# A change to a kernel

A Trainium2 kernel in Tile. Each change is traced through the code before it is run; then its result is given, and at the end why.

## The inputs

From the reference program:

~~~python
kernel_name = 'mk_sandwich_d2_jaxref_r8_7ec8b8'
~~~

The reference program's inputs, by name, type and shape:

~~~text
L0_attn_x: float32 [16, 256, 128]
L0_attn_in_proj_w: float32 [128, 512]
L0_attn_conv_w: float32 [256, 4]
L0_attn_conv_b: float32 [256]
L0_attn_x_proj_w: float32 [256, 40]
L0_attn_dt_proj_w: float32 [8, 256]
L0_attn_dt_proj_b: float32 [256]
L0_attn_A_log: float32 [256, 16]
L0_attn_D_param: float32 [256]
L0_attn_out_proj_w: float32 [256, 128]
L0_ffn_wq: float32 [128, 128]
L0_ffn_bq: float32 [128]
L0_ffn_wk: float32 [128, 128]
L0_ffn_bk: float32 [128]
L0_ffn_wv: float32 [128, 128]
L0_ffn_bv: float32 [128]
L0_ffn_wo: float32 [128, 128]
L0_ffn_bo: float32 [128]
L0_ffn_ln1_g: float32 [128]
L0_ffn_ln1_b: float32 [128]
L0_ffn_ln2_g: float32 [128]
L0_ffn_ln2_b: float32 [128]
L0_ffn_wr: float32 [128, 8]
L0_ffn_w1: float32 [8, 128, 512]
L0_ffn_b1: float32 [8, 512]
L0_ffn_w2: float32 [8, 512, 128]
L0_ffn_b2: float32 [8, 128]
L1_attn_W_qkv: float32 [128, 384]
L1_attn_b_qkv: float32 [384]
L1_attn_W_out: float32 [128, 128]
L1_attn_b_out: float32 [128]
L1_ffn_wqkv: float32 [2, 128, 1536]
L1_ffn_q_scale: float32 [2, 64]
L1_ffn_k_scale: float32 [2, 64]
L1_ffn_wo: float32 [2, 512, 128]
L1_ffn_ln_g: float32 [2, 128]
L1_ffn_ln_b: float32 [2, 128]
L1_ffn_w1: float32 [2, 128, 682]
L1_ffn_b1: float32 [2, 682]
L1_ffn_w2: float32 [2, 341, 128]
L1_ffn_b2: float32 [2, 128]
~~~

## The kernel

This version passes the check below. Parts that the changes do not touch are left out, as marked.

~~~python
from contextlib import ExitStack
import numpy as np
import concourse.bass as bass
import concourse.tile as tile
from concourse import mybir
from concourse._compat import with_exitstack
F32 = mybir.dt.float32
F32R = mybir.dt.float32r
BF16 = mybir.dt.bfloat16
I32 = mybir.dt.int32
AF = mybir.ActivationFunctionType
ALU = mybir.AluOpType
AX = mybir.AxisListType
PSUM = bass.MemoryType.PSUM
EPS = 1e-5
def host_constants():
    c = {}
    p = np.arange(128)
    sel8 = np.zeros((128, 8, 128), np.float32)
    for gi in range(8):
        for col in range(128):
            sel8[:, gi, col] = ((p % 64) // 8 == gi) & ((p % 8) == col // 16)
    c["c_sel8"] = sel8
    selT = np.zeros((128, 4, 32), np.float32)
    for j in range(4):
        selT[p, j, j * 8 + p // 16] = 1.0
    c["c_selT"] = selT
    c["c_ident"] = np.eye(128, dtype=np.float32)
    c["c_iota8"] = np.tile(np.arange(8, dtype=np.float32), (128, 1))
    sc0 = np.ones((128, 16, 5), np.float32)
    sc0[:, :, 0] = 0.0
    c["c_scan0"] = sc0
    c["c_off2"] = np.tile(np.array([[1, -1], [0, 1023]], np.float32), (128, 1, 1))
    sB = np.zeros((128, 2, 128), np.float32)
    for i in range(2):
        for col in range(128):
            sB[8 + 16 * i + col % 16, i, col] = sB[72 + 16 * i + col % 16, i, col] = 1.0
    c["c_selB"] = sB
    c["c_bd4"] = np.where((p[:, None] % 32) // 8 == np.arange(32)[None, :] // 8, 0.0, -1e30).astype(np.float32)
    o2 = np.zeros((128, 32), np.float32)
    o2[0:64, 0] = o2[64:128, 1] = 1.0
    c["c_ones2"] = o2
    c["c_zero"] = np.zeros((128, 256), np.float32)
    c["c_slot"] = (p[:, None] + 128 * np.arange(8)[None, :]).astype(np.float32)
    c["c_tri"] = np.triu(np.ones((128, 128), np.float32), 1)
    c["c_bd"] = (p[:, None] // 8 == np.arange(16)[None, :]).astype(np.float32)
    lm = np.full((128, 384), -1e30, np.float32)
    q, k = np.arange(128)[:, None], np.arange(256)[None, :]
    def ok(qi):
        win = qi // 64
        return (k <= qi) & (qi <= k + 64) & (k // 64 <= win) & (k // 64 >= win - 1)
# ... lines 52 to 54 left out
    c["c_lmask2"] = np.ascontiguousarray(lm2)
    f = np.float32
    half = np.arange(0, 64, 2, dtype=f)
    inv = (f(1.0) / np.power(f(10000.0), half / f(64))).astype(f)
    tt = np.arange(256, dtype=f)
    fr = tt[:, None] * inv[None, :]
    fr = np.concatenate([fr, fr], axis=-1)
    base = (half + f(0.4 * 64)) / f(1.4 * 64)
    sc = np.power(base[None, :], ((tt - f(128)) / f(32))[:, None])
    sc = np.concatenate([sc, sc], axis=-1)
    sg = np.where(np.arange(64) < 32, f(-1), f(1))[None, :]
    cos, sin = np.cos(fr), np.sin(fr) * sg
    rot = np.stack([cos * sc, sin * sc, cos / sc, sin / sc], axis=1).astype(f)
    rt = np.tile(rot.reshape(256, 2, 2, 64).transpose(3, 1, 2, 0), (2, 1, 1, 1))
    c["c_rotT"] = np.ascontiguousarray(rt)
# ... lines 70 to 77 left out
def sandwich_kernel(ctx, tc, t, stages=(1, 2, 3, 4, 5), NU=8):
    nc = tc.nc
    V, A, G, T, S = nc.vector, nc.scalar, nc.gpsimd, nc.tensor, nc.sync
    C = 1024
    per = ctx.enter_context(tc.tile_pool(name="per", bufs=1))
    dram = ctx.enter_context(tc.tile_pool(name="dram", bufs=1, space=bass.MemoryType.DRAM))
    def ldc(pool, name, shape, src, eng=None):
        x = pool.tile(shape, F32, tag=name, name=name)
        (eng or S).dma_start(x, src)
        return x
    def column(pool, name, src):
        return ldc(pool, name, [128, 1], src.rearrange("(p o) -> p o", o=1))
    A.preload_act_table_set("natural_log_exp_and_others")
    X = per.tile([128, 32, 128], F32, tag="X", name="X")
# ... lines 92 to 95 left out
    LG = per.tile([128, 32, 8], F32, tag="LG", name="LG")
    IX = per.tile([128, 32, 2], F32, tag="IX", name="IX")
    LC = per.tile([128, 32, 2], F32, tag="LC", name="LC")
    MX = per.tile([128, 32, 2], F32, tag="MX", name="MX")
    iot = ldc(per, "iot", [128, 8], t["c_iota8"])
    cnt16 = per.tile([128, 16], F32, tag="cnt16", name="cnt16")
    V.memset(cnt16, 0.0)
    x2d = dram.tile([128, 32, 128], F32, tag="x2d", name="x2d")
    bufs = [dram.tile([8 * C, 128], F32, tag=f"buf{j}", name=f"buf{j}") for j in range(2)]
    ybuf = dram.tile([8 * C, 128], F32, tag="ybuf", name="ybuf")
    scat = []
    def rsqrt_eps(pool, var, n, tag, clip=False, shape=None):
        ve = pool.tile([128, n], F32, tag=tag + "ve", name=tag + "ve")
        if clip:
            vv = ve.rearrange("p (a b c d) -> p a b c d", b=shape[1], c=shape[2], d=shape[3]) if shape else ve
            V.tensor_scalar(vv, var, 1e-24, None, ALU.max)
        else:
            V.tensor_scalar(ve, var, EPS, None, ALU.add)
        y = pool.tile([128, n], F32, tag=tag + "y", name=tag + "y")
        A.activation(y, ve, AF.Ln)
        A.activation(y, y, AF.Exp, scale=-0.5)
        q = pool.tile([128, n], F32, tag=tag + "q", name=tag + "q")
        V.tensor_tensor(q, y, y, ALU.mult)
        V.scalar_tensor_tensor(q, q, -0.5, ve, ALU.mult, ALU.mult)
        r = pool.tile([128, n], F32, tag=tag + "r", name=tag + "r")
        V.scalar_tensor_tensor(r, q, 1.5, y, ALU.add, ALU.mult)
        return r
    def row_stats(pool, srcs, tag):
        n = len(srcs)
        st = pool.tile([128, n, 6], F32, tag=tag + "st", name=tag + "st")
        mv = pool.tile([128, n, 2], F32, tag=tag + "mv", name=tag + "mv")
        for i, s in enumerate(srcs):
            V.bn_stats(st[:, i, :], s)
            V.bn_aggr(mv[:, i, :], st[:, i, :])
        return mv
    def scale_shift(pool, mv, r, n, tag):
        s = pool.tile([128, n], F32, tag=tag + "ss", name=tag + "ss")
        V.scalar_tensor_tensor(s, mv[:, :, 0], -1.0, r, ALU.mult, ALU.mult)
        return s
    def ln_coeffs(pool, srcs, tag):
        mv = row_stats(pool, srcs, tag)
        r = rsqrt_eps(pool, mv[:, :, 1], len(srcs), tag)
        return r, scale_shift(pool, mv, r, len(srcs), tag), mv
    def g_affine(out, in_, scale, shift):
        G.tensor_scalar(out, in_, scale, shift, ALU.mult, ALU.add)
    def transposes(dst, srcs):
        for i, s in enumerate(srcs):
            T.transpose(dst[:, 128 * i:128 * i + 128], s, ident)
    def pipeline(parts):
        steps = sorted(((a + (b - a) * i / n, k) for k, (a, b, n, _) in enumerate(parts) for i in range(n)))
        for _, k in steps:
            next(parts[k][3], None)
        for p in parts:
            assert next(p[3], "end") == "end"
    def phase1():
        with ExitStack() as pc:
            w = pc.enter_context(tc.tile_pool(name="mw", bufs=1))
            psg = pc.enter_context(tc.tile_pool(name="psg", bufs=2, space=PSUM))
            psy = pc.enter_context(tc.tile_pool(name="psy", bufs=1, space=PSUM))
            psm = pc.enter_context(tc.tile_pool(name="psm", bufs=1, space=PSUM))
            pss = pc.enter_context(tc.tile_pool(name="pss", bufs=2, space=PSUM))
            psa = pc.enter_context(tc.tile_pool(name="psa", bufs=2, space=PSUM))
            def ld(name, shape, src, eng=None):
                return ldc(w, name, shape, src, eng)
            def wt(name, shape, dt=F32):
                return w.tile(shape, dt, tag=name, name=name)
            setup = tc.tile_pool(name="mset", bufs=1)
# ... lines 163 to 175 left out
            sel8f = ldc(sp, "sel8f", [128, 8, 128], t["c_sel8"], A)
            sel8 = wt("sel8", [128, 8, 128], F32R)
            V.tensor_copy(sel8, sel8f)
            wc = sp.tile([128, 4, 256], F32, tag="wc", name="wc")
            for k in range(4):
                V.tensor_tensor(wc[:, k, :], inw[:, 0:256], cwb[:, :, k], ALU.mult)
            def split(name, shape, src):
                hi, lo = wt(name + "h", shape, F32R), wt(name + "l", shape, F32R)
                A.copy(hi, src)
                V.tensor_tensor(lo, src, hi, ALU.subtract)
                return hi, lo
            wcs = split("wc", [128, 4, 256], wc)
            wzs = split("wz", [128, 256], inw[:, 256:512])
            dtws = split("dtw", [128, 256], dtw)
            selBf = ldc(sp, "selBf", [128, 2, 128], t["c_selB"])
            selB = wt("selB", [128, 2, 128], F32R)
            V.tensor_copy(selB, selBf)
            zf = ldc(sp, "zf", [128, 256], t["c_zero"])
            pjs = []
            for i in range(2):
                d = wt(f"pj{i}", [128, 512], F32R)
                for q in range(2):
                    V.tensor_copy(d[:, 256 * q:256 * q + 256], zf)
                pjs.append(d)
            pa = psm.tile([128, 512], F32, tag="m", name="pa")
            T.transpose(pa[:, 0:32], alog, ident[0:32, 0:32])
            aneg = wt("aneg", [128, 32])
            A.activation(aneg, pa[:, 0:32], AF.Exp)
            V.tensor_scalar(aneg, aneg, -1.0, None, ALU.mult)
            das = []
            for i in range(3):
                d = wt(f"da{i}", [128, 2, 256])
                G.memset(d, 0.0)
                das.append(d)
            xT, xL = (wt(nm, [128, 2, 259], F32R) for nm in ("xT", "xL"))
            for d in (xT, xL):
                V.tensor_copy(d[:, :, 0:3], zf[:, 0:6].rearrange("p (b t) -> p b t", b=2))
            aw = {nm: ld("aw" + nm, [128, 128], t["L0_ffn_w" + nm], A) for nm in "qkvo"}
            l1g, l1b = column(w, "l1g", t["L0_ffn_ln1_g"]), column(w, "l1b", t["L0_ffn_ln1_b"])
            l2g, l2b = column(w, "l2g", t["L0_ffn_ln2_g"]), column(w, "l2b", t["L0_ffn_ln2_b"])
            bcol = {nm: column(w, "ab" + nm, t["L0_ffn_b" + nm]) for nm in "qkv"}
            bo_bc = ld("bo_bc", [128, 128], t["L0_ffn_bo"].partition_broadcast(128))
            wr = ld("wr", [128, 8], t["L0_ffn_wr"])
            SC = 8 ** -0.5
            pb = psm.tile([128, 512], F32, tag="m", name="pb")
            for i, nm in enumerate("qkv"):
                T.matmul(pb[:, i:i + 1], aw[nm], l1b, start=True, stop=True)
            for i, nm in enumerate("qkv"):
                V.tensor_tensor(bcol[nm], bcol[nm], pb[:, i:i + 1], ALU.add)
            V.tensor_scalar(bcol["q"], bcol["q"], SC, None, ALU.mult)
            V.tensor_scalar(aw["q"], aw["q"], l1g, SC, ALU.mult, ALU.mult)
            V.tensor_scalar(aw["k"], aw["k"], l1g, None, ALU.mult)
            V.tensor_scalar(aw["v"], aw["v"], l1g, None, ALU.mult)
            onesf = wt("onesf", [128, 128])
            V.memset(onesf, 1.0)
            bvx, l2x = sp.tile([128, 128], F32, tag="bvx", name="bvx"), sp.tile([128, 128], F32, tag="l2x", name="l2x")
            V.tensor_scalar(bvx, onesf, bcol["v"], None, ALU.mult)
            V.tensor_scalar(l2x, onesf, l2b, None, ALU.mult)
            pb2 = psa.tile([128, 512], F32, tag="a", name="pb2")
            T.matmul(pb2[:, 0:128], bvx, aw["o"], start=True, stop=True)
            T.matmul(pb2[:, 128:136], l2x, wr, start=True, stop=True)
            V.tensor_tensor(bo_bc, bo_bc, pb2[:, 0:128], ALU.add)
            br_bc = wt("br_bc", [128, 8])
            V.tensor_copy(br_bc, pb2[:, 128:136])
            V.tensor_scalar(wr, wr, l2g, None, ALU.mult)
            Q4fs, K4fs = [], []
            for i in range(2):
                for lst, nm, val in ((Q4fs, "Q4f", 0.0), (K4fs, "K4f", 1.0)):
                    d = wt(f"{nm}{i}", [128, 4, 256])
                    G.memset(d, val)
                    lst.append(d)
            VXs = []
            for i in range(3):
                vx = wt(f"VX{i}", [128, 2, 16, 32])
                G.memset(vx, 0.0)
                G.memset(vx[:, :, :, 8:9], 1.0)
                VXs.append(vx)
            tri = ld("tri", [128, 128], t["c_tri"])
            sc0 = ld("sc0", [128, 16, 5], t["c_scan0"])
            off2 = ld("off2", [128, 2, 2], t["c_off2"])
            zt = wt("zt", [128, 1, 128])
            G.memset(zt, 0.0)
            for b in bufs:
                for q in range(8):
                    S.dma_start(b[C * q:C * q + C, :].rearrange("(p i) d -> p i d", p=128), zt.to_broadcast([128, 8, 128]))
            setup.__exit__(None, None, None)
            fk = pc.enter_context(tc.tile_pool(name="fk", bufs=2))
            ak = pc.enter_context(tc.tile_pool(name="ak", bufs=2))
            sm = pc.enter_context(tc.tile_pool(name="sm", bufs=2))
            nda = [0]
            def ft(name, shape=None, dt=F32, bufs=3):
                return fk.tile(shape or [128, 512], dt, tag="ftmp" if dt == F32 else "ftmpr", bufs=bufs, name=name)
            fronts = {}
            def front(u):
# ... lines 270 to 274 left out
                pT = psm.tile([128, 512], F32, tag="m", name="pT")
                transposes(pT, [xn[:, i, :] for i in range(4)])
                pTb = pT.rearrange("p (b t) -> p b t", b=2)
                A.copy(xT[:, :, 3:259], pTb)
                V.tensor_tensor(xL[:, :, 3:259], pTb, xT[:, :, 3:259], ALU.subtract)
                yield
                xz = fk.tile([128, 4, 512], F32, tag="xz", name="xz")
                for c in range(4):
                    px = psm.tile([128, 2, 256], F32, tag="m", name="px")
                    cs = slice(128 * (c % 2), 128 * (c % 2) + 128)
                    taps = [(wcs, k, slice(k, k + 256)) for k in range(4)] if c < 2 else [(wzs, None, slice(3, 259))]
                    mms = []
                    for (wh, wl), k, ts in taps:
                        wh, wl = (x[:, cs] if k is None else x[:, k, cs] for x in (wh, wl))
                        mms += [(wh, xT[:, :, ts]), (wh, xL[:, :, ts]), (wl, xT[:, :, ts])]
                    for n, (a, b) in enumerate(mms):
                        T.matmul(px, a, b, start=(n == 0), stop=(n == len(mms) - 1))
                    if c < 2:
                        A.activation(xz[:, c, :], px.rearrange("p b t -> p (b t)"), AF.Identity, bias=convb[:, c:c + 1])
                    else:
                        A.copy(xz[:, c, :], px.rearrange("p b t -> p (b t)"))
                    yield
                A.activation(xz, xz, AF.Silu)
                tc.keep_in_program_order(A.preload_act_table_set("natural_log_exp_and_others"))
                pd = psm.tile([128, 512], F32, tag="m", name="pd")
# ... lines 300 to 302 left out
                A.copy(pj[0:40], pd[0:40])
                V.tensor_tensor(pj[64:104], pd[0:40], pj[0:40], ALU.subtract)
                yield
                rep = []
                for i, nm in enumerate("BC"):
                    pb = psm.tile([128, 512], F32, tag="m", name="pb" + nm)
                    T.matmul(pb, selB[:, i, :], pj, start=True, stop=True)
                    rp = fk.tile([128, 512], F32, tag="rep" + nm, name="rep" + nm)
                    A.copy(rp, pb)
                    rep.append(rp)
                    yield
                stk = {}
                for dc in range(2):
                    pe = psm.tile([128, 512], F32, tag="m", name="pe")
                    for n, x in enumerate(dtws):
                        T.matmul(pe, x[:, 128 * dc:128 * dc + 128], pj, start=(n == 0), stop=(n == 1))
                    b = dtb[:, dc:dc + 1]
                    e1, dt = ft("e1"), ft("dt")
                    A.activation(e1, pe, AF.Abs, bias=b)
                    A.activation(dt, pe, AF.Relu, bias=b)
                    A.activation(e1, e1, AF.Exp, scale=-1.0)
                    A.activation(e1, e1, AF.Ln, bias=1.0)
                    G.tensor_tensor(dt, dt, e1, ALU.add)
                    du = ft("du")
                    G.tensor_tensor(du, dt, xz[:, dc, :], ALU.mult)
                    for nm, src in (("t", dt), ("u", du)):
                        for h in range(2):
                            k = fk.tile([128, 512], F32R, tag=f"st{nm}{h}", bufs=2, name=f"st{nm}{h}")
                            r0 = slice(64 * h, 64 * h + 64)
                            A.copy(k[64 * h:64 * h + 64], src[r0])
                            if h == 0:
                                V.tensor_tensor(k[64:128], src[r0], k[0:64], ALU.subtract)
                            else:
                                V.tensor_tensor(k[0:64], src[r0], k[64:128], ALU.subtract)
                            stk[nm, dc, h] = k
                        yield
                fronts[u] = xz, rep, stk
            def loop(u):
                xz, rep, stk = fronts.pop(u)
                Xu = X[:, 4 * u:4 * u + 4, :]
                yg = fk.tile([128, 2, 512], F32, tag="yg", bufs=1, name="yg")
                for dc in range(2):
                    py = psy.tile([128, 512], F32, tag="y", name="py")
                    for j in range(4):
                        hcs = []
                        for ct in range(4):
                            gl = ct * 4 + j
                            g, half, gi = dc * 16 + gl, gl // 8, gl % 8
                            p1 = psg.tile([128, 2, 256], F32, tag="g", name="p1")
# ... lines 352 to 355 left out
                            p2 = psg.tile([128, 512], F32, tag="g", name="p2")
                            T.matmul(p2, sel8[:, gi, :], stk["u", dc, half], start=True, stop=True)
                            hh = fk.tile([128, 512], F32, tag="h", bufs=5, name="hh")
                            V.tensor_tensor(hh, p2, rep[0], ALU.mult)
                            V.tensor_tensor_scan(hh, da.rearrange("p b t -> p (b t)"), hh, 0.0, ALU.mult, ALU.add)
                            G.tensor_tensor(hh, hh, rep[1], ALU.mult)
                            hcs.append(hh)
                            yield
                        for ct in range(4):
# ... lines 365 to 367 left out
                po = psy.tile([128, 4, 128], F32, tag="y", name="po")
# ... lines 369 to 372 left out
                lno = fk.tile([128, 4, 128], F32, tag="h", bufs=5, name="lno")
                for i in range(4):
                    V.tensor_scalar(lno[:, i, :], po[:, i, :], mv[:, i, 0:1], r[:, i:i + 1], ALU.subtract, ALU.mult)
                G.tensor_tensor(Xu, Xu, lno, ALU.add)
            def at(name, shape=None, tag=None, dt=F32, bufs=2):
                return ak.tile(shape or [128, 256], dt, tag=tag or name, bufs=bufs, name=name)
            def pa(name, shape):
                return psa.tile(shape, F32, tag="a", name=name)
            heads = {}
            def attn_qkv(b):
                Q4f, K4f = Q4fs[b % 2], K4fs[b % 2]
                Xb = X[:, 2 * b:2 * b + 2, :]
                r, s, mv = ln_coeffs(sm, [Xb[:, i, :] for i in range(2)], "c")
                v2 = sm.tile([128, 2], F32, tag="v2", name="v2")
                V.tensor_tensor(v2, mv[:, :, 1], r, ALU.mult)
                V.tensor_tensor(v2, v2, r, ALU.mult)
                r1 = rsqrt_eps(sm, v2, 2, "d")
                rr = sm.tile([128, 2, 2], F32, tag="rr", name="rr")
                V.tensor_tensor(rr[:, 0, :], r, r1, ALU.mult)
                V.tensor_tensor(rr[:, 1, :], s, r1, ALU.mult)
                rs = sm.tile([128, 2, 2], F32, tag="rs1", bufs=5, name="rs1")
                V.tensor_copy(rs[:, 0, :], r)
                V.tensor_copy(rs[:, 1, :], s)
                hn = at("hn", [128, 2, 128], "atmp")
                for i in range(2):
                    A.activation(hn[:, i, :], Xb[:, i, :], AF.Identity, scale=rr[:, 0, i:i + 1], bias=rr[:, 1, i:i + 1])
                ph = pa("ph", [128, 256])
                transposes(ph, [hn[:, i, :] for i in range(2)])
                hT = at("hT", None, "atmp")
                A.copy(hT, ph)
                yield
                VX = VXs[b % 3]
                pq = pa("pq", [128, 2, 256])
                xq = at("xq", [128, 2, 256], "xq", bufs=1)
                for i, nm in enumerate("qk"):
                    T.matmul(pq[:, i, :], aw[nm], hT, start=True, stop=True)
                for i, nm in enumerate("qk"):
                    A.activation(xq[:, i, :], pq[:, i, :], AF.Identity, bias=bcol[nm])
                yield
                hi = at("hi", [128, 2, 256], "qhi", F32R, 1)
                lo = at("lo", [128, 2, 256], "qlo", F32R, 1)
                V.tensor_copy(hi, xq)
                V.tensor_tensor(lo, xq, hi, ALU.subtract)
                K4 = at("K4", [128, 4, 256], "K4", F32R, 3)
                Q4 = at("Q4", [128, 4, 256], "Q4", F32R)
                for i, (nm, f, d) in enumerate((("q", Q4f, Q4), ("k", K4f, K4))):
                    sd = dram.tile([16, 3, 8, 256], F32, tag="sd" + nm, bufs=2, name="sd" + nm)
                    for j, x in enumerate((hi, lo, hi) if i == 0 else (hi, hi, lo)):
                        S.dma_start(sd[:, j], x[:, i, :].bitcast(F32))
                    for r_ in range(4):
                        S.dma_start(f[32 * r_:32 * r_ + 24], sd.rearrange("(g r) j d t -> r (j d) g t", r=4)[r_])
                    G.tensor_scalar(d, f, 1.0, 0.0, ALU.mult, ALU.add)
                    yield
                pv = pa("pv", [128, 2, 128])
                for i in range(2):
                    T.matmul(pv[:, i, :], hT[:, 128 * i:128 * i + 128], aw["v"], start=True, stop=True)
                A.copy(VX[:, :, :, 0:8], pv.rearrange("p i (h d) -> p i h d", h=16))
                heads[b] = Q4, K4, rs
            def attn_max(b):
                Q4, K4, rs = heads[b]
                Q4f = Q4fs[b % 2]
                nmx = sm.tile([128, 2, 4, 4], F32, tag="nmx", name="nmx")
                for i in range(2):
                    for r_ in range(4):
                        for g in (0, 2):
                            pS = pss.tile([128, 2, 256], F32, tag="s", name="pS")
                            for k in range(2):
                                T.matmul(pS[:, k, :], Q4[32 * r_:32 * r_ + 24, g + k, 128 * i:128 * i + 128], K4[32 * r_:32 * r_ + 24, g + k, :], start=True, stop=True)
                            V.tensor_reduce(nmx[:, i, g:g + 2, r_], pS, AX.X, ALU.max, negate=True)
                            yield
                nm2 = sm.tile([128, 2, 16, 2], F32R, tag="nm2", name="nm2")
                nmf = nmx.rearrange("p i g r -> p i (g r)")
                V.tensor_copy(nm2[:, :, :, 0], nmf)
                V.tensor_tensor(nm2[:, :, :, 1], nmf, nm2[:, :, :, 0], ALU.subtract)
                pm = pa("pm", [32, 256])
                transposes(pm, [nm2[:, i].rearrange("p h j -> p (h j)").bitcast(F32) for i in range(2)])
                mT = at("mT", [32, 256], "atmp")
                A.copy(mT, pm)
                md = dram.tile([16, 2, 256], F32, tag="md", bufs=2, name="md")
                S.dma_start(md.rearrange("h j t -> (h j) t"), mT)
                for r_ in range(4):
                    S.dma_start(Q4f[32 * r_ + 24:32 * r_ + 26], md.rearrange("(g r) j t -> r j g t", r=4)[r_])
                Q4b = at("Q4b", [128, 4, 256], dt=F32R)
                G.tensor_scalar(Q4b, Q4f, 1.0, 0.0, ALU.mult, ALU.add)
                heads[b] = Q4b, K4, rs
            def attn_out(b, H2s):
                ho = 2 * (b % 2)
                if ho == 0:
                    H2s[b // 2] = ak.tile([128, 4, 128], F32, tag="H2", name="H2")
                H2 = H2s[b // 2]
                Q4b, K4, rs = heads.pop(b)
                VX = VXs[b % 3]
                ogs = [at("og", [128, 2, 256]) for _ in range(2)]
                for g in range(4):
                    po = pa("po", [128, 256])
                    es = []
                    for r_ in range(4):
                        pS = pss.tile([128, 2, 256], F32, tag="s", name="pST")
                        for kt in range(2):
                            T.matmul(pS[:, kt, :], K4[32 * r_:32 * r_ + 26, g, 128 * kt:128 * kt + 128], Q4b[32 * r_:32 * r_ + 26, g, :], start=True, stop=True)
                        e = ak.tile([128, 2, 256], F32, tag="E", bufs=5, name="E")
                        A.activation(e, pS, AF.Exp)
                        es.append(e)
                        yield
                    for kt in range(2):
                        for r_ in range(4):
                            T.matmul(po[32 * r_:32 * r_ + 32, :], VX[:, kt, 4 * g + r_, :], es[r_][:, kt, :], start=(kt == 0), stop=(kt == 1))
                    A.copy(ogs[g // 2][:, g % 2, :], po)
                    yield
                o = at("o", [128, 2, 16, 8], "otmp")
                for i in range(2):
                    pt = pa("pt", [128, 16, 32])
                    for g in range(4):
                        T.transpose(pt[:, 4 * g:4 * g + 4, :].rearrange("p r k -> p (r k)"), ogs[g // 2][:, g % 2, 128 * i:128 * i + 128], ident)
                    rc = sm.tile([128, 16], F32, tag="rc", name="rc")
                    V.reciprocal(rc, pt[:, :, 8])
                    V.tensor_tensor(o[:, i], pt[:, :, 0:8], rc[:, :, None].to_broadcast([128, 16, 8]), ALU.mult)
                pt2 = pa("pt2", [128, 256])
                transposes(pt2, [o[:, i].rearrange("p h d -> p (h d)") for i in range(2)])
                oT = at("oT", None, "otmp")
                A.copy(oT, pt2)
                yield
                xnb = at("xnb", [128, 2, 128], bufs=1)
                for i in range(2):
                    g_affine(xnb[:, i, :], X[:, 2 * b + i, :], rs[:, 0, i:i + 1], rs[:, 1, i:i + 1])
                G.tensor_tensor(xnb, xnb, bo_bc[:, None, :].to_broadcast([128, 2, 128]), ALU.add)
                pw = pa("pw", [128, 2, 128])
                for i in range(2):
                    T.matmul(pw[:, i, :], oT[:, 128 * i:128 * i + 128], aw["o"], start=True, stop=True)
                X2 = at("X2", [128, 2, 128], "otmp")
                V.tensor_tensor(X2, pw, xnb, ALU.add)
                S.dma_start(x2d[:, 2 * b:2 * b + 2, :], X2)
                yield
                r, s, _ = ln_coeffs(sm, [X2[:, i, :] for i in range(2)], "e")
                for i in range(2):
                    g_affine(H2[:, ho + i, :], X2[:, i, :], r[:, i:i + 1], s[:, i:i + 1])
                p3 = pa("p3", [128, 256])
                transposes(p3, [H2[:, ho + i, :] for i in range(2)])
                h2T = at("h2T", None, "otmp")
                A.copy(h2T, p3)
                pl = pa("pl", [128, 2, 8])
                for i in range(2):
                    T.matmul(pl[:, i, :], h2T[:, 128 * i:128 * i + 128], wr, start=True, stop=True)
                V.tensor_tensor(LG[:, 2 * b:2 * b + 2, :], pl, br_bc[:, None, :].to_broadcast([128, 2, 8]), ALU.add)
            def route(u, H2s):
                H2 = H2s.pop(u)
                us = slice(4 * u, 4 * u + 4)
                io = iot[:, None, :].to_broadcast([128, 4, 8])
                oh = sm.tile([128, 4, 2, 8], F32, tag="oh", name="oh")
                lg = LG[:, us, :]
                for j in range(2):
                    mx, ix = MX[:, us, j], IX[:, us, j]
                    V.tensor_reduce(mx, lg, AX.X, ALU.max)
                    q = sm.tile([128, 4, 8], F32, tag="rq", name="rq")
                    V.tensor_tensor(q, lg, mx[:, :, None].to_broadcast([128, 4, 8]), ALU.is_equal)
                    V.scalar_tensor_tensor(q, q, -8.0, io, ALU.mult, ALU.add)
                    V.tensor_reduce(ix, q, AX.X, ALU.min)
                    V.tensor_tensor(oh[:, :, j, :], q, ix[:, :, None].to_broadcast([128, 4, 8]), ALU.is_equal)
                    if j == 0:
                        lg = sm.tile([128, 4, 8], F32, tag="lg2", name="lg2")
# ... lines 533 to 536 left out
                pp = psa.tile([128, 2, 4, 16], F32, tag="a", name="pp")
                T.matmul(pp[:, 0].rearrange("p i e -> p (i e)"), tri, ohf, start=True, stop=True)
                T.matmul(pp[:, 1].rearrange("p i e -> p (i e)"), onesf, ohf, start=True, stop=True)
                arr = sm.tile([128, 16, 5], F32, tag="arr", name="arr")
                V.tensor_copy(arr[:, :, 0], cnt16)
                V.tensor_copy(arr[:, :, 1:5], pp[:, 1].rearrange("p i e -> p e i"))
                inc = sm.tile([128, 16, 5], F32, tag="inc", name="inc")
                V.tensor_tensor_scan(inc.rearrange("p e i -> p (e i)"), sc0.rearrange("p e i -> p (e i)"), arr.rearrange("p e i -> p (e i)"), 0.0, ALU.mult, ALU.add)
                V.tensor_copy(cnt16, inc[:, :, 4])
                loc = sm.tile([128, 4, 16], F32, tag="loc", name="loc")
# ... lines 547 to 549 left out
                v = sm.tile([128, 4, 2], F32, tag="rv", name="rv")
                V.tensor_scalar(v, lcs, float(C), -65536.0, ALU.is_lt, ALU.mult)
                sl = sm.tile([128, 4, 2], F32, tag="rs", name="rs")
                V.tensor_tensor(sl, lcs, off2[:, 0:1, :].to_broadcast([128, 4, 2]), ALU.mult)
                V.tensor_tensor(sl, sl, off2[:, 1:2, :].to_broadcast([128, 4, 2]), ALU.add)
                V.scalar_tensor_tensor(sl, ixs, float(C), sl, ALU.mult, ALU.add)
                si = sm.tile([128, 4, 2], I32, tag="si", bufs=3, name="si")
                V.scalar_tensor_tensor(si, v, 65536.0, sl, ALU.add, ALU.add)
                for i in range(4):
                    for j in range(2):
                        ins = G.indirect_dma_start(bufs[j][:], bass.IndirectOffsetOnAxis(ap=si[:, i, j:j + 1], axis=0), H2[:, i, :], None, bounds_check=8 * C - 1, oob_is_err=False)
                        for k in scat:
                            tc.declare_no_dep(ins.ins, k.ins, reason="distinct rows")
                        scat.append(ins)
                yield
            parts, H2 = [], {}
            AT = 3.01
            for u in range(NU):
                if 1 in stages:
                    parts.append((2 * u + -2, 2 * u + 0, 14, front(u)))
                    parts.append((2 * u, 2 * u + 2, 34, loop(u)))
                if 2 in stages:
                    for b in (2 * u, 2 * u + 1):
                        at_ = b + AT
                        parts.append((at_ + -1, at_ + -1 + 1, 5, attn_qkv(b)))
                        parts.append((at_ + 0, at_ + 0 + 1, 18, attn_max(b)))
                        parts.append((at_ + 1.5, at_ + 1.5 + 1.1, 25, attn_out(b, H2)))
                    parts.append((at_ + 1.5 + 1.2, at_ + 1.5 + 1.3, 2, route(u, H2)))
            pipeline(parts)
    def phase2():
        with ExitStack() as pc:
            w = pc.enter_context(tc.tile_pool(name="ew", bufs=1))
            wk = pc.enter_context(tc.tile_pool(name="ek", bufs=2))
            sm = pc.enter_context(tc.tile_pool(name="es", bufs=1))
            psm = pc.enter_context(tc.tile_pool(name="epsm", bufs=4, space=PSUM))
            psh = pc.enter_context(tc.tile_pool(name="epsh", bufs=4, space=PSUM))
            def s3(name, shape=None, dt=F32):
                return sm.tile(shape or [128, 32, 8], dt, tag=name, name=name)
# ... lines 588 to 592 left out
            b1c = w.tile([128, 8, 4], F32, tag="b1c", name="b1c")
            sid = ldc(w, "sid", [128, 8], t["c_slot"])
            pb = psm.tile([128, 512], F32, tag="m", name="pb1")
            T.transpose(pb[:, 0:32], b1r, ident[0:32, 0:32])
            V.tensor_copy(b1c, pb[:, 0:32].rearrange("p (e k) -> p e k", e=8))
            pb2 = psm.tile([128, 512], F32, tag="m", name="pb2")
# ... lines 599 to 602 left out
            w1h = w.tile([128, 8, 512], F32R, tag="w1h", name="w1h")
            w1l = w.tile([128, 8, 512], F32R, tag="w1l", name="w1l")
            for e in range(8):
                V.tensor_scalar(w1h[:, e], w1f[:, e], g2c, None, ALU.mult)
                V.scalar_tensor_tensor(w1l[:, e], w1f[:, e], g2c, w1h[:, e], ALU.mult, ALU.subtract)
            n1 = cnt16[:, 0:8]
            m2 = s3("m2", [128, 8, 8])
            V.tensor_tensor(m2, sid[:, None, :].to_broadcast([128, 8, 8]), n1[:, :, None].to_broadcast([128, 8, 8]), ALU.is_ge)
            ybs = []
            for e in range(8):
                be = []
                for j in range(2):
                    b = wk.tile([128, 8, 128], F32, tag=f"be{j}", name=f"be{j}")
                    d = S.dma_start(b, bufs[j][C * e:C * e + C, :].rearrange("(i p) d -> p i d", p=128))
                    for k in scat:
                        tc.add_manual_dep(d.ins, k.ins.name, mybir.DependencyInfo(mybir.DependencyClass.Sync, mybir.DependencyReason.DATA), reason="rows are in place")
                    be.append(b)
                for i in range(8):
                    V.scalar_tensor_tensor(be[0][:, i, :], be[1][:, i, :], m2[:, e, i:i + 1], be[0][:, i, :], ALU.mult, ALU.add)
                ye = wk.tile([128, 8, 128], F32, tag="ye", name="ye")
                for hf in range(2):
                    pt = psm.tile([128, 512], F32, tag="m", name="pt")
                    transposes(pt, [be[0][:, 4 * hf + i, :] for i in range(4)])
                    xh = wk.tile([128, 512], F32R, tag="xh", name="xh")
                    xl = wk.tile([128, 512], F32R, tag="xl", name="xl")
                    A.copy(xh, pt)
                    V.tensor_tensor(xl, pt, xh, ALU.subtract)
                    hs = []
                    for k in range(4):
                        ph = psh.tile([128, 512], F32, tag="h", name="ph")
                        sl = slice(128 * k, 128 * k + 128)
                        T.matmul(ph, w1h[:, e, sl], xh, start=True, stop=False)
                        T.matmul(ph, w1h[:, e, sl], xl, start=False, stop=False)
                        T.matmul(ph, w1l[:, e, sl], xh, start=False, stop=True)
                        h = wk.tile([128, 512], F32, tag=f"hh{k}", name=f"hh{k}")
                        if k % 2:
                            V.tensor_scalar(h, ph, b1c[:, e, k:k + 1], 0.0, ALU.add, ALU.max)
                        else:
                            A.activation(h, ph, AF.Relu, bias=b1c[:, e, k:k + 1])
                        hs.append(h)
                    py = psm.tile([128, 4, 128], F32, tag="m", name="py")
                    for i in range(4):
                        for k in range(4):
                            T.matmul(py[:, i, :], hs[k][:, 128 * i:128 * i + 128], w2f[:, e, k, :], start=(k == 0), stop=(k == 3))
                    V.tensor_tensor(ye[:, 4 * hf:4 * hf + 4, :], py, b2b[:, e:e + 1, :].to_broadcast([128, 4, 128]), ALU.add)
                S.dma_start(ybuf[C * e:C * e + C, :].rearrange("(i p) d -> p i d", p=128), ye)
            def bc8(x):
                return x[:, :, None].to_broadcast([128, 32, 8])
# ... lines 651 to 682 left out
            for u in range(NU):
                x2 = wk.tile([128, 4, 128], F32, tag="x2", name="x2")
                S.dma_start(x2, x2d[:, 4 * u:4 * u + 4, :])
                for i in range(4):
                    ti = 4 * u + i
                    for j, p in enumerate((p1, p2)):
                        y = wk.tile([128, 128], F32, tag="yy", bufs=8, name="yy")
# ... lines 690 to 696 left out
    def phase3():
        with ExitStack() as pc:
            w = pc.enter_context(tc.tile_pool(name="lw", bufs=1))
            psq = pc.enter_context(tc.tile_pool(name="lpq", bufs=2, space=PSUM))
            pss = pc.enter_context(tc.tile_pool(name="lps", bufs=3, space=PSUM))
            pso = pc.enter_context(tc.tile_pool(name="lpo", bufs=1, space=PSUM))
            psf = pc.enter_context(tc.tile_pool(name="lpf", bufs=2, space=PSUM))
            SC = 8 ** -0.5
            setup = tc.tile_pool(name="lset", bufs=1)
# ... lines 706 to 709 left out
            cwo = w.tile([128, 4, 4, 128], F32, tag="cwo", name="cwo")
# ... lines 711 to 721 left out
            selR = w.tile([16, 4, 128], F32R, tag="selR", name="selR")
            V.tensor_copy(selR, selRf)
            Ysh = []
            for i in range(2):
                d = w.tile([128, 4, 128], F32, tag=f"Ysh{i}", name=f"Ysh{i}")
                V.memset(d, 0.0)
                Ysh.append(d)
            ge = w.tile([128, 3, 512], F32, tag="ge", name="ge")
            V.memset(ge[:, 2, :], 0.0)
            def split(name, shape, src):
                hi = w.tile(shape, F32R, tag=name + "h", name=name + "h")
                lo = w.tile(shape, F32R, tag=name + "l", name=name + "l")
                A.copy(hi, src)
                V.tensor_tensor(lo, src, hi, ALU.subtract)
                return hi, lo
            L = []
            for l in range(2):
# ... lines 739 to 743 left out
                b1 = w.tile([128, 6], F32, tag=f"b1{l}", name=f"b1{l}")
                pb = psf.tile([128, 512], F32, tag="f", name="pb")
# ... lines 746 to 758 left out
                w2 = w.tile([128, 3, 128], F32, tag=f"w2{l}", name=f"w2{l}")
# ... lines 760 to 763 left out
                tabs = w.tile([128, 2, 2, 256], F32, tag=f"tab{l}", name=f"tab{l}")
                qs = sp.tile([128, 2, 2], F32, tag="qs", name="qs")
# ... lines 766 to 776 left out
            wk = pc.enter_context(tc.tile_pool(name="lk", bufs=1))
            sm = pc.enter_context(tc.tile_pool(name="ls", bufs=2))
            def sb(name, shape=None, tag=None, dt=F32, bufs=1):
                return wk.tile(shape or [128, 4, 128], dt, tag=tag or name, bufs=bufs, name=name)
            def st(name, shape, dt=F32):
                return sm.tile(shape, dt, tag=name, name=name)
            def pf(name, shape):
                return psf.tile(shape, F32, tag="f", name=name)
            def pq(name, shape):
                return psq.tile(shape, F32, tag="q", name=name)
            def norm4(dst, src, tag):
                r, s, _ = ln_coeffs(sm, [src[:, i, :] for i in range(4)], tag)
                for i in range(4):
                    g_affine(dst[:, i, :], src[:, i, :], r[:, i:i + 1], s[:, i:i + 1])
            Ys, QK, OT = {}, {}, {}
            def attn1(u):
# ... lines 793 to 857 left out
                yd = dram.tile([512, 128], F32, tag="yd", bufs=2, name="yd")
# ... lines 859 to 864 left out
            def begin(u):
                Y = Ys[u] = sb("Y", bufs=4)
                norm4(Y, X[:, 4 * u:4 * u + 4, :], "i")
                yield
            def finish(u):
                Y, Xu = Ys.pop(u), X[:, 4 * u:4 * u + 4, :]
                norm4(Y, Y, "j")
                G.tensor_tensor(Xu, Xu, Y, ALU.add)
                yield
            def shifted(ysh, Y):
                S.dma_start(ysh[:, :, 0:64], Y[:, :, 0:64])
                S.dma_start(ysh[1:128, :, 64:128], Y[0:127, :, 64:128])
                S.dma_start(ysh[0:1, 1::2, 64:128], Y[127:128, 0::2, 64:128])
            def hilo(src, n, pool, tag):
                pt = pool("pth", [128, 128 * n])
                transposes(pt, [src[:, i, :] for i in range(n)])
                hi, lo = (sb(x, [128, 128 * n], x + tag, F32R) for x in ("hi", "lo"))
                A.copy(hi, pt)
                V.tensor_tensor(lo, pt, hi, ALU.subtract)
                return hi, lo
            def mm3(out, lh, rh):
                T.matmul(out, lh[0], rh[0], start=True, stop=False)
                T.matmul(out, lh[0], rh[1], start=False, stop=False)
                T.matmul(out, lh[1], rh[0], start=False, stop=True)
# ... lines 889 to 896 left out
                def get(c):
                    pR = pf("pR", [128, 2, 256])
                    for k in range(2):
                        T.matmul(pR[:, k, :], selR[:, 2 * c + k, :], rT, start=True, stop=True)
                    return pR
                return get
            def qkv(b, l):
# ... lines 904 to 907 left out
                rq = sm.tile([128, 2, 8], F32, tag="rq", bufs=3, name="rq")
# ... lines 909 to 957 left out
            def inner(b, l):
# ... lines 959 to 963 left out
                for n in range(5):
                    if n < 4:
                        pp = [pss.tile([128, 2, 128], F32, tag="s", name="ps") for _ in range(2)]
# ... lines 967 to 973 left out
                        E = got[n] = sb("E", [128, 2, 2, 128], bufs=3)
# ... lines 975 to 978 left out
                    if n > 0:
                        c = n - 1
                        E = got.pop(c)
                        pt = pss.tile([128, 2, 2, 128], F32, tag="s", name="pte")
# ... lines 983 to 985 left out
                        if c % 2 == 0:
                            po = pso.tile([128, 2, 256], F32, tag="o", name="po")
# ... lines 988 to 1065 left out
_INS = [
# ... lines 1067 to 1074 left out
def kernel(**inputs):
    import concourse.bacc as bacc
    from concourse.bass_utils import run_bass_kernel_spmd
    nc = bacc.Bacc("TRN2", target_bir_lowering=False, num_devices=1)
    arrays = {n: np.ascontiguousarray(inputs[n]) for n in _INS}
    arrays.update(host_constants())
    aps = {n: nc.dram_tensor(n, a.shape, mybir.dt.from_np(a.dtype), kind="ExternalInput").ap() for n, a in arrays.items()}
    aps["out"] = nc.dram_tensor("out", (16, 256, 128), F32, kind="ExternalOutput").ap()
    with tile.TileContext(nc, schedule_with_timeline_sim=True) as tc:
        sandwich_kernel(tc, aps)
    r = run_bass_kernel_spmd(nc, [arrays], core_ids=[0])
    return r.results[0]["out"]
~~~

## The check

Each version is built for the chip and then run in the instruction-level simulator with its race detector on. The run must end, and the outputs must be finite and agree with the reference within bounds. A version can fail by a data race, a semaphore race, a deadlock, NaN or inf, wrong values, a read of memory that it has not written, or a refusal by the build. The simulator fills memory that was never written with NaN and refuses most reads of bytes that still belong to an earlier tile. Tile gives a tile its slot at its first write; tiles of one tag take their slots in the order in which the code first writes them, while other ready work may be reordered; a deadlock over slots is found when the kernel is built.

## Change 1, to the kernel above

~~~diff
--- before.py
+++ after.py
@@ -40,6 +40,7 @@
     o2 = np.zeros((128, 32), np.float32)
     o2[0:64, 0] = o2[64:128, 1] = 1.0
     c["c_ones2"] = o2
+    c["c_e2"] = (np.arange(32)[:, None] // 2 == np.arange(16)[None, :]).astype(np.float32)
     c["c_zero"] = np.zeros((128, 256), np.float32)
     c["c_slot"] = (p[:, None] + 128 * np.arange(8)[None, :]).astype(np.float32)
     c["c_tri"] = np.triu(np.ones((128, 128), np.float32), 1)
@@ -238,12 +239,13 @@
             br_bc = wt("br_bc", [128, 8])
             V.tensor_copy(br_bc, pb2[:, 128:136])
             V.tensor_scalar(wr, wr, l2g, None, ALU.mult)
-            Q4fs, K4fs = [], []
+            Kzs, sdq = [], []
             for i in range(2):
-                for lst, nm, val in ((Q4fs, "Q4f", 0.0), (K4fs, "K4f", 1.0)):
-                    d = wt(f"{nm}{i}", [128, 4, 256])
-                    G.memset(d, val)
-                    lst.append(d)
+                d = wt(f"Kz{i}", [128, 4, 4, 256])
+                G.memset(d, 0.0)
+                for r_ in range(4):
+                    G.memset(d[32 * r_:32 * r_ + 32, :, r_, :], 1.0)
+                Kzs.append(d)
             VXs = []
             for i in range(3):
                 vx = wt(f"VX{i}", [128, 2, 16, 32])
@@ -255,6 +257,10 @@
             off2 = ld("off2", [128, 2, 2], t["c_off2"])
             zt = wt("zt", [128, 1, 128])
             G.memset(zt, 0.0)
+            for i in range(2):
+                d = dram.tile([16, 32, 256], F32, tag=f"sdq{i}", name=f"sdq{i}")
+                S.dma_start(d[:, 24:32, :].rearrange("h p (a c) -> h (p a) c", a=2), zt[0:16].to_broadcast([16, 16, 128]))
+                sdq.append(d)
             for b in bufs:
                 for q in range(8):
                     S.dma_start(b[C * q:C * q + C, :].rearrange("(p i) d -> p i d", p=128), zt.to_broadcast([128, 8, 128]))
@@ -380,7 +386,7 @@
                 return psa.tile(shape, F32, tag="a", name=name)
             heads = {}
             def attn_qkv(b):
-                Q4f, K4f = Q4fs[b % 2], K4fs[b % 2]
+                Kz, sd = Kzs[b % 2], sdq[b % 2]
                 Xb = X[:, 2 * b:2 * b + 2, :]
                 r, s, mv = ln_coeffs(sm, [Xb[:, i, :] for i in range(2)], "c")
                 v2 = sm.tile([128, 2], F32, tag="v2", name="v2")
@@ -403,41 +409,41 @@
                 yield
                 VX = VXs[b % 3]
                 pq = pa("pq", [128, 2, 256])
-                xq = at("xq", [128, 2, 256], "xq", bufs=1)
+                hi = at("hi", [128, 2, 256], "qhi", F32R, 1)
+                lo = at("lo", [128, 2, 256], "qlo", F32R, 1)
                 for i, nm in enumerate("qk"):
                     T.matmul(pq[:, i, :], aw[nm], hT, start=True, stop=True)
                 for i, nm in enumerate("qk"):
-                    A.activation(xq[:, i, :], pq[:, i, :], AF.Identity, bias=bcol[nm])
-                yield
-                hi = at("hi", [128, 2, 256], "qhi", F32R, 1)
-                lo = at("lo", [128, 2, 256], "qlo", F32R, 1)
-                V.tensor_copy(hi, xq)
-                V.tensor_tensor(lo, xq, hi, ALU.subtract)
-                K4 = at("K4", [128, 4, 256], "K4", F32R, 3)
-                Q4 = at("Q4", [128, 4, 256], "Q4", F32R)
-                for i, (nm, f, d) in enumerate((("q", Q4f, Q4), ("k", K4f, K4))):
-                    sd = dram.tile([16, 3, 8, 256], F32, tag="sd" + nm, bufs=2, name="sd" + nm)
-                    for j, x in enumerate((hi, lo, hi) if i == 0 else (hi, hi, lo)):
-                        S.dma_start(sd[:, j], x[:, i, :].bitcast(F32))
-                    for r_ in range(4):
-                        S.dma_start(f[32 * r_:32 * r_ + 24], sd.rearrange("(g r) j d t -> r (j d) g t", r=4)[r_])
-                    G.tensor_scalar(d, f, 1.0, 0.0, ALU.mult, ALU.add)
-                    yield
+                    A.activation(hi[:, i, :], pq[:, i, :], AF.Identity, bias=bcol[nm])
+                for i, nm in enumerate("qk"):
+                    V.scalar_tensor_tensor(lo[:, i, :], pq[:, i, :], bcol[nm], hi[:, i, :], ALU.add, ALU.subtract)
+                yield
+                for j, x in enumerate((hi, lo, hi)):
+                    S.dma_start(sd[:, 8 * j:8 * j + 8], x[:, 0, :].bitcast(F32))
+                Q4 = at("Q4", [128, 4, 256], "Q4", F32, 2)
+                S.dma_start(Q4, sd.rearrange("(g r) p t -> (r p) g t", r=4))
+                yield
+                sk = dram.tile([16, 3, 8, 256], F32, tag="sdk", bufs=2, name="sdk")
+                for j, x in enumerate((hi, hi, lo)):
+                    S.dma_start(sk[:, j], x[:, 1, :].bitcast(F32))
+                for r_ in range(4):
+                    S.dma_start(Kz[32 * r_:32 * r_ + 24, :, r_, :], sk.rearrange("(g r) j d t -> r (j d) g t", r=4)[r_])
+                yield
                 pv = pa("pv", [128, 2, 128])
                 for i in range(2):
                     T.matmul(pv[:, i, :], hT[:, 128 * i:128 * i + 128], aw["v"], start=True, stop=True)
                 A.copy(VX[:, :, :, 0:8], pv.rearrange("p i (h d) -> p i h d", h=16))
-                heads[b] = Q4, K4, rs
+                heads[b] = Q4, Kz.bitcast(F32R), rs
             def attn_max(b):
-                Q4, K4, rs = heads[b]
-                Q4f = Q4fs[b % 2]
+                Q4, Kz, rs = heads[b]
+                Q4r = Q4.bitcast(F32R)
                 nmx = sm.tile([128, 2, 4, 4], F32, tag="nmx", name="nmx")
                 for i in range(2):
                     for r_ in range(4):
                         for g in (0, 2):
                             pS = pss.tile([128, 2, 256], F32, tag="s", name="pS")
                             for k in range(2):
-                                T.matmul(pS[:, k, :], Q4[32 * r_:32 * r_ + 24, g + k, 128 * i:128 * i + 128], K4[32 * r_:32 * r_ + 24, g + k, :], start=True, stop=True)
+                                T.matmul(pS[:, k, :], Q4r[:, g + k, 128 * i:128 * i + 128], Kz[:, g + k, r_, :], start=True, stop=True)
                             V.tensor_reduce(nmx[:, i, g:g + 2, r_], pS, AX.X, ALU.max, negate=True)
                             yield
                 nm2 = sm.tile([128, 2, 16, 2], F32R, tag="nm2", name="nm2")
@@ -451,16 +457,14 @@
                 md = dram.tile([16, 2, 256], F32, tag="md", bufs=2, name="md")
                 S.dma_start(md.rearrange("h j t -> (h j) t"), mT)
                 for r_ in range(4):
-                    S.dma_start(Q4f[32 * r_ + 24:32 * r_ + 26], md.rearrange("(g r) j t -> r j g t", r=4)[r_])
-                Q4b = at("Q4b", [128, 4, 256], dt=F32R)
-                G.tensor_scalar(Q4b, Q4f, 1.0, 0.0, ALU.mult, ALU.add)
-                heads[b] = Q4b, K4, rs
+                    S.dma_start(Q4[32 * r_ + 24:32 * r_ + 26], md.rearrange("(g r) j t -> r j g t", r=4)[r_])
             def attn_out(b, H2s):
                 ho = 2 * (b % 2)
                 if ho == 0:
                     H2s[b // 2] = ak.tile([128, 4, 128], F32, tag="H2", name="H2")
                 H2 = H2s[b // 2]
-                Q4b, K4, rs = heads.pop(b)
+                Q4, Kz, rs = heads.pop(b)
+                Q4r = Q4.bitcast(F32R)
                 VX = VXs[b % 3]
                 ogs = [at("og", [128, 2, 256]) for _ in range(2)]
                 for g in range(4):
@@ -469,7 +473,7 @@
                     for r_ in range(4):
                         pS = pss.tile([128, 2, 256], F32, tag="s", name="pST")
                         for kt in range(2):
-                            T.matmul(pS[:, kt, :], K4[32 * r_:32 * r_ + 26, g, 128 * kt:128 * kt + 128], Q4b[32 * r_:32 * r_ + 26, g, :], start=True, stop=True)
+                            T.matmul(pS[:, kt, :], Kz[:, g, r_, 128 * kt:128 * kt + 128], Q4r[:, g, :], start=True, stop=True)
                         e = ak.tile([128, 2, 256], F32, tag="E", bufs=5, name="E")
                         A.activation(e, pS, AF.Exp)
                         es.append(e)
~~~

### Trace

1. Hunks in order.
 - `host_constants` gains `c_e2`, [32,16]. `kernel` makes a DRAM tensor for every array, and no printed line reads this one.
 - Setup replaces `Q4f`/`K4f` with two persistent tiles `Kz0`/`Kz1`, [128,4,4,256] F32. These are memset to 0, with ones in the diagonal block of each r_.
 - Two DRAM tiles `sdq0`/`sdq1`, [16,32,256], get rows 24:32 zeroed from `zt`.
 - `attn_qkv` drops `xq` and writes `hi`/`lo` straight from PSUM. `Q4` becomes an F32 tile, tag "Q4", 2 bufs, filled by DMA. The keys go by DMA into `Kz`. The 3-buffered `K4` is gone.
 - `attn_max` reads full-height `Q4r`/`Kz`, then writes the max rows into `Q4` itself. `Q4b` is gone.
 - `attn_out` reads `Kz` and `Q4r`.

2. Does it fit? Per partition, removed: four 4 KiB tiles (16), `xq` 2, `K4` 12, `Q4b` 8, total 38 KiB. Added: `Kz` 2 × 16 = 32 KiB. The footprint shrinks.

3. Are shapes and initial bytes right? For the pad rows, `d[:, 24:32, :]` viewed as h (p a) c is [16,16,128], and `zt[0:16]` broadcast matches. `sd` rows 0..23 come from three writes of 8 rows, rows 24..31 from the zero fill. `sd.rearrange("(g r) p t -> (r p) g t")` merges r (stride 32·256) and p (stride 256), giving [128,4,256]. All of `Q4` is therefore written before its first read. All of `Kz` is memset.

4. Is the arithmetic the same at full height? For block r_, `Kz[:, g, r_, :]` is zero on the other three quadrants and holds keys in rows 32r_..+23, ones in rows 24..31. Query rows 24..31 are zero in `attn_max`. In `attn_out` rows 24 and 25 carry the negated max in two parts, times one. The sum is what 26 rows gave before. Contraction 128 and 512 columns fit one bank.

5. Are the new operands legal? `V.scalar_tensor_tensor(lo, pq, bcol, hi, ...)` has one PSUM tensor, one SBUF tensor and a [128,1] scalar, which VectorE accepts: the Trainium skill's PSUM page allows at most one PSUM tensor input. The DMAs touch SBUF and DRAM only. `Kz` and `Q4` are F32 tiles bitcast to F32R for TensorE. Their values are rounded parts, zeros and ones, so the numbers are exact. The Trainium skill does not say whether a builder insists on an F32R producer; this stays open.

6. Step counts of `attn_qkv`: yields after `hT`, after `hi`/`lo`, after `Q4`, after `Kz`, then the tail. That is 4 yields, 5 calls, matching the 5 in `parts`. `pipeline` puts call i at a + (b−a)·i/n. For batch b:
 - `attn_qkv`: b+2.01 + 0.2i. `Q4` is written at i=2 (b+2.41), `Kz` at i=3 (b+2.61).
 - `attn_max`: b+3.01 + i/18.
 - `attn_out`: b+4.51 + 0.044i.
 
7. Is `Kz[b % 2]` free when batch b+2 writes it? That write is traced at b+4.61. `attn_out(b)` has made calls i=0,1,2 (4.51, 4.554, 4.598) by then. Call 3 (4.642, g=0, r_=3) and everything up to g=3 are traced after it. Take b=0: keys of batch 2 enter `Kz0` at 4.61, and from 4.642 `attn_out(0)` multiplies batch 0's queries with batch 2's keys. Tile orders by traced order, so this would be no race but wrong scores. `K4` had three buffers, and nothing printed takes over that role. This would give wrong values if the kernel got to run.

8. Same question for `Q4`, tag "Q4", two slots. Formerly its last reader was `attn_max(b)`, ending before b+4.01. Now `Q4r` is read in `attn_out(b)`. There g = i//5 and r_ = i%5 for i%5 < 4, so the last read, g=3, r_=3, is call 18, at b+4.51+0.792 = b+5.302. The third tile, `Q4(b+2)`, is first written at b+4.41, before `attn_out(b)` is even traced. Its slot is `Q4(b)`'s, released only after all accessors, including call 18.

9. Is that only a delay, with later work moved ahead of the waiting DMA? The early calls of `attn_out(b)` do not need `Q4(b+2)`. The write to `Kz` of batch b+2 comes from `sk`, built from `hi`/`lo`, so it can proceed as well. Up to b+5.01 the scheduler can step around the stalled DMA.

10. Past b+5.01: `attn_max(b+2)` starts there. Its first call writes `pS`, tag "s" of `pss`, by a matmul that reads `Q4r` of b+2. `attn_out(b)` also takes `pST` from tag "s". Calls i=12 (5.038, g=2, r_=2), 13, 15..18 are traced after that `pS`. Tiles of one tag get first written in code order, so those `pST` tiles cannot overtake it.

11. Follow the circle with b=0:
 - `Q4(2)` DMA (4.41) needs the slot of `Q4(0)`.
 - `Q4(0)` is released after `attn_out(0)` call 18 (5.302).
 - Call 18 writes a `pST` of tag "s", behind `attn_max(2)`'s first `pS` (5.01).
 - That `pS` matmul reads `Q4(2)`.
 
 The circle closes, using only printed lines. Batches 0, 1 and 2 all exist with NU=8. In the passing version `Q4b(b+2)` was first written at about b+5.95, after 5.302, and `Q4(b)` was finished before b+4.01, so neither closed a circle.

12. Other places. `sdq[b % 2]` is rewritten at b+4.41, after its only reader was traced at b+2.41. The `md` writes into `Q4` are traced after the `attn_max` reads and before `attn_out`, in each batch. `VXs` with three tiles is rewritten at b+5.81, after the last VX read at call 19 (5.346).

13. Weighing. Two faults are certain from the schedule: the slot circle on tag "Q4", and stale ownership of `Kz`. The first should be met while the kernel is built, before any value is computed. The second would show as wrong values. A refusal over the bitcast operands remains possible, but no printed line supports it. The forecast is a deadlock over slots.

Verdict before the run: it deadlocks (chance of passing: 3 in 100).

### Result

The version deadlocked.

~~~text
DeadlockException: Deadlock detected!
Tile xnb_3007 (needed by I-3008, InstTensorScalarPtr from kernel.py::141) is waiting for a slot of tag 'xnb' (without tag= or offset=, a tile's tag is its name) of pool 'ak' (bufs=1); all of that tag's slots are held by xnb_2412.
Tile Q4_1863 (needed by I-1864, InstDMACopy from kernel.py::424) is waiting for a slot of tag 'Q4' (without tag= or offset=, a tile's tag is its name) of pool 'ak' (bufs=2); all of that tag's slots are held by Q4_1109, Q4_1434.
Tile rs1_4010 (needed by I-4011, InstTensorCopy from kernel.py::400) is waiting for a slot of tag 'rs1' (without tag= or offset=, a tile's tag is its name) of pool 'sm' (bufs=5); all of that tag's slots are held by rs1_1301, rs1_1725, rs1_2175, rs1_2782, rs1_3403.
Tile rr_4007 (needed by I-4008, InstTensorTensor from kernel.py::397) is waiting for a slot of tag 'rr' (without tag= or offset=, a tile's tag is its name) of pool 'sm' (bufs=2); all of that tag's slots are held by rr_2779, rr_3400.
Tile cr_5218 (needed by I-5219, InstTensorScalarPtr from kernel.py::122) is waiting for a slot of tag 'cr' (without tag= or offset=, a tile's tag is its name) of pool 'sm' (bufs=2); all of that tag's slots are held by cr_3990, cr_4611.
Tile cmv_6433 (needed by I-6435, InstBNStatsAggregate from kernel.py::130) is waiting for a slot of tag 'cmv' (without tag= or offset=, a tile's tag is its name) of pool 'sm' (bufs=2); all of that tag's slots are held by cmv_5205, cmv_5826.
Tile cst_7626 (needed by I-7628, InstBNStats from kernel.py::129) is waiting for a slot of tag 'cst' (without tag= or offset=, a tile's tag is its name) of pool 'sm' (bufs=2); all of that tag's slots are held by cst_6432, cst_7053.
If the tiles on a line above must be live at the same time, raise bufs= for their tag or give some of them another tag.
  line 1087, in kernel: with tile.TileContext(nc, schedule_with_timeline_sim=True) as tc:
~~~

## Trying a fix

Step 11 found it: Q4_1863, batch 2's query tile, awaits a slot held by Q4_1109 and Q4_1434. Step 7's early `Kz` overwrite lies behind. Every last read, `attn_out(b)` call 18, must be traced before batch b+2's writes; retiming serves both without another 16 KiB `Kz`.

~~~diff
--- before.py
+++ after.py
@@ -576,7 +576,7 @@
                     for b in (2 * u, 2 * u + 1):
                         at_ = b + AT
-                        parts.append((at_ + -1, at_ + -1 + 1, 5, attn_qkv(b)))
+                        parts.append((at_ - 0.5, at_, 5, attn_qkv(b)))
                         parts.append((at_ + 0, at_ + 0 + 1, 18, attn_max(b)))
-                        parts.append((at_ + 1.5, at_ + 1.5 + 1.1, 25, attn_out(b, H2)))
+                        parts.append((at_ + 1.0, at_ + 1.9, 25, attn_out(b, H2)))
                     parts.append((at_ + 1.5 + 1.2, at_ + 1.5 + 1.3, 2, route(u, H2)))
             pipeline(parts)
~~~

Call 18 of `attn_out(b)` moves to b+4.658. `Q4(b+2)` is first written at b+4.71 and `Kz` at b+4.81, so both reuses follow the last reads. `attn_qkv` still ends before `attn_max`, whose last call, b+3.954, precedes `attn_out` at b+4.01. Space and counts stay unchanged. The hidden risk is a refusal of the F32 tiles bitcast to F32R, whose producers are memsets and DMAs. Chance of passing: 72 in 100.

The patched version passed the check.

The run confirms that the retimed order builds and that its values agree in the check, bitcasts included; it was not run on a chip. The patch cures the fault for the check and gives up the earlier start of `attn_qkv`. "Every last read ... must" is too strict for `Q4`: a third buffer would also serve. Neither changed line was tested alone.

## Why change 1 failed

The deciding rule, that tiles of one tag are first written in code order, comes from the check's description. It turns a late slot release into a circle when the release stands behind a reader of the waiting tile. Before the change `attn_out` read a separate `Q4b`, `Q4` ended in `attn_max`, and the keys had three `K4` buffers.

On a chip. The build stops while the instructions are being ordered, so no program exists and nothing reaches a chip.

The trace in hindsight. The forecast of the trace was right. Step 11 decided it, on the timing of steps 8 and 10; the message confirms the Q4 wait but does not print the pS/pST link. One figure is false: step 11 puts the first write of `Q4b(b+2)` at "about b+5.95". It falls in call 16 of `attn_max(b+2)`, at b+5.01 + 16/18 = b+5.90, still after 5.302.

The stale `Kz` of step 7 was never run, because the deadlock came first. The patched version moves the rewrite to b+4.81, behind the last read at b+4.658. It keeps both bitcasts and passes, so step 5's open doubt about them is settled for this check.

To carry over. When a change makes a later stage read a rotating tile directly instead of a copy, find the reuse `bufs` batches on and check that the last read is traced before it, or that nothing, such as a shared tag, a data dependence or a fixed engine order, puts that read behind a use of the waiting tile. For a persistent tile picked by index, the last read has to be traced before the rewrite in any case.
